# Mamba selective-scan layer followed by a chunk-per-expert gated feed-forward network

A Trainium2 kernel in raw Bass, and a series of changes to it. Each change is traced through the code, then its result is given.

The kernel cuts the sequence into E chunks of TC = 512 tokens, and each iteration scans one chunk while it prepares the next and runs the output projection and expert of the one before. In each of Q = 32 tiles, `bu` on GpSimd or the vector engine, or `feed` at the start of chunk 0, writes the input products into one of four `ring` slots, the scalar engine writes exponentials into two `ebank` banks, and the vector engine scans in place. TensorE transposes, projects and contracts into shared banks whose owners are planned in `PLACE`, with `full` and `free` semaphores for filling and reading. Most other order comes from `Event` semaphores, whose waits turn a chunk and an index into a running count. In the last chunk, tiles from QH = 16 on are halved in time so that the expert's first half can start early.

## The inputs

The reference program's inputs, by name, type and shape:

~~~text
L0_attn_x: float32 [1, 4096, 256]
L0_attn_rms_w: float32 [256]
L0_attn_W_in: float32 [256, 1024]
L0_attn_conv_w: float32 [512, 1, 4]
L0_attn_conv_b: float32 [512]
L0_attn_W_x: float32 [512, 544]
L0_attn_W_dt: float32 [512, 512]
L0_attn_A_log: float32 [512, 16]
L0_attn_W_out: float32 [512, 256]
L0_ffn_w1: float32 [8, 256, 704]
L0_ffn_w3: float32 [8, 256, 704]
L0_ffn_w2: float32 [8, 704, 256]
~~~

## The kernel

This version passes the check below. Parts that the changes do not touch are left out, as marked.

~~~python
import concourse.bass as bass
from concourse import mybir
from contextlib import ExitStack
f32 = mybir.dt.float32
bf16 = mybir.dt.bfloat16
ALU = mybir.AluOpType
ACT = mybir.ActivationFunctionType
def mamba_moe_layer(nc, x, rms_w, W_in, conv_w, conv_b, W_x, W_dt, A_log, W_out, w1, w3, w2, out):
    T, D = x.shape[1], x.shape[2]
    DI, N = A_log.shape
    TAPS = conv_w.shape[2]
    E, _, FF = w1.shape
    P = 128
    TC = T // E
    NT = TC // P
    KD = D // P
    ND = DI // P
    HALO = TAPS - 1
    NG = 2
    GPD = N // NG
    Q = ND * GPD
    NS = Q * NG
    RING = 4
    HC = 4
    LAG = 3
    AHEAD = 3
    SG = 4
    SQ = SG // NG
    POOL_BU = (1, 4, 7, 10, 11, 14, 17, 18, 21, 22, 23, 24, 27, 29)
    DVE_BU = tuple(q for q in range(Q) if q not in POOL_BU)
    POOL_BU_0 = (1, 2, 6, 8, 12, 13, 18, 19, 22, 23, 28, 30)
    DVE_BU_0 = tuple(q for q in range(Q) if q not in POOL_BU_0)
    POOL_BU_E = (1, 4, 7, 8, 10, 11, 14, 16, 19, 20, 21, 23, 25, 26, 29)
    DVE_BU_E = tuple(q for q in range(Q) if q not in POOL_BU_E)
    QH = Q // 2
    HF = TC // 2
    SN = 2 * NG
    LAG_E = 2
    SWITCH = 24
    FT = FF // P
    FR = FF - FT * P
    W = 2 * N
    assert FR * 2 == P and Q % RING == 0 and Q % HC == 0 and TC == 512 and GPD * NG == N and N % SG == 0
    EPS = 1e-5
    ctx = ExitStack()
    with ctx:
        def sb(name, shape, dt=f32):
            return ctx.enter_context(nc.sbuf_tensor(name, shape, dt))
        def pb(name):
            return ctx.enter_context(nc.psum_tensor(name, [P, TC], f32))
        def sem(name):
            return ctx.enter_context(nc.semaphore(name))
# ... lines 53 to 91 left out
        wc_kept = nc.dram_tensor("wc_kept", [P, ND * DI], f32, kind="Internal")
        bc_kept = nc.dram_tensor("bc_kept", [W, TC], f32, kind="Internal")
# ... lines 94 to 101 left out
        NB = len(gbank)
        PLAN = [
# ... lines 104 to 114 left out
        SETUP = [
# ... lines 116 to 119 left out
        FIRST = [
# ... lines 121 to 127 left out
            (20, "front", "DT", 0, 23.5), (21, "scan", "YT", 1, 23.2), (25, "front", "DT", 1, 29.2), (26, "front", "DT", 2, 26.5),
            (27, "front", "DT", 3, 32.4), (29, "scan", "YT", 2, 31.4), (31, "next", "XT", 0, 31.5)]
        FINAL = [
            (3, "back", "YT", 3, 4.4), (4, "back", "M", 0, 8.9), (4, "back", "M", 1, 8.7), (10, "back", "OXT", 0, 10.9),
            (11, "back", "GATE", 0, 13.2), (12, "scan", "YT", 0, 12.9), (12, "back", "GATE", 1, 13.4), (13, "back", "GATE", 2, 14.2),
            (13, "back", "GATE", 3, 14.4), (14, "back", "GATE", 4, 15.2), (14, "back", "TAIL", 0, 16.9), (14, "back", "UP", 0, 16.3),
            (16, "back", "UP", 1, 16.6), (17, "back", "UP", 2, 17.3), (17, "back", "UP", 3, 17.6), (18, "back", "UP", 4, 18.4), (18, "scan", "YT", 1, 19.4),
            (19, "back", "DOWN", 0, 22.9), (20, "back", "DOWN", 1, 23.9), (21, "ahead", "M", 0, 28.9),
            (23, "ahead", "YH", 0, 24.4), (25, "ahead", "YH", 1, 26.2), (26, "ahead", "M", 1, 40.0), (28, "ahead", "OXH", 0, 28.6),
            (28, "ahead", "GT", 0, 29.6), (29, "ahead", "GT", 1, 30.5), (30, "ahead", "YH", 2, 30.9), (30, "ahead", "GT", 2, 31.4),
            (31, "ahead", "UH", 0, 31.9), (31, "ahead", "UH", 1, 34.2)]
        LAST = [
            (0, "back", "UH", 2, 3.2), (2, "back", "YH", 3, 2.9), (4, "back", "DN", 0, 9.0), (6, "back", "OXH", 1, 7.0),
            (7, "back", "DN", 1, 9.2), (8, "back", "GT", 5, 9.6), (8, "back", "UH", 5, 9.8), (9, "back", "GT", 3, 10.2),
            (10, "back", "UH", 3, 11.0), (11, "back", "GT", 4, 11.5), (12, "back", "UH", 4, 12.8), (13, "back", "DN", 2, 14.0),
            (14, "back", "DN", 3, 15.0)]
        BANKS = {"XT": KD, "OXT": KD}
        WHOLE = ("IN", "CV", "RES", "DT", "GATE", "UP", "TAIL", "YT", "XT", "OXT", "M", "DOWN", "OXH")
        PLACE, made, used = {}, [0] * NB, [""] * NB
        out_at = [-100.0] * NB
        def here(part, i):
            if part in ("late", "late x"):
                return i == 0, -1
# ... lines 151 to 178 left out
        def has_scan(i):
            return 0 <= i < E
# ... lines 181 to 184 left out
        def wait_full(e, i, name, k):
            b, n = PLACE[i, name, k]
            e.wait_ge(full[b], n)
            return gbank[b]
        def wait_read(e, i, name, k):
            b, n = PLACE[i, name, k]
            e.wait_ge(free[b], n)
# ... lines 192 to 196 left out
        def wait_dt(e, c, d):
            wait_read(e, c - 1, "DT", d)
        def filled(ins, i, name, k):
            ins.then_inc(full[PLACE[i, name, k][0]], 1)
        def read_out(ins, i, name, k):
            ins.then_inc(free[PLACE[i, name, k][0]], 1)
        class Event:
            def __init__(self, name, number, in_first=None):
                self.sem, self.number = sem("s_" + name), number
                self.in_first = number if in_first is None else in_first
            def wait(self, e, c, j=None):
                if j is None:
                    j = self.in_first if c == 0 else self.number
                n = c * self.number + j + (self.in_first - self.number if c > 0 else 0)
                if n > 0:
                    e.wait_ge(self.sem, n)
            def by(self, ins):
                ins.then_inc(self.sem, 1)
        x_in, x1_in, w13_in, w2_in, stored, win_in, wc_in, bc_out = (Event(n, k) for n, k in (
            ("x_in", 16), ("x1_in", 16), ("w13_in", 64), ("w2_in", 32), ("stored", 16), ("win_in", 16), ("wc_in", 16), ("bc_out", 16)))
# ... lines 217 to 223 left out
        halo_ok = Event("halo_ok", 1)
        xs_ok = Event("xs_ok", ND)
        soft = Event("soft", 3 * ND)
        u_ok = Event("u_ok", ND)
        ub_ok = Event("ub_ok", ND)
        sr_ok = Event("sr_ok", 1)
        bud_ok = Event("bud_ok", len(DVE_BU), len(DVE_BU_0))
        bup_ok = Event("bup_ok", len(POOL_BU), len(POOL_BU_0))
        e_ok = Event("e_ok", NS)
        h_ok = Event("h_ok", NS)
        st_ok = Event("st_ok", Q // 2)
        ch_ok = Event("ch_ok", Q)
        y_ok = Event("y_ok", Q)
        yv_ok = Event("yv_ok", ND)
# ... lines 238 to 243 left out
        scales2 = Event("scales2", 1)
        xn2_ok = Event("xn2_ok", NT)
        silu_ok = Event("silu_ok", 3)
        def before(tiles, q):
            return sum(t < q for t in tiles)
        def pool_bu(c):
            return POOL_BU_0 if c == 0 else POOL_BU_E if c == E - 1 else POOL_BU
        def dve_bu(c):
            return DVE_BU_0 if c == 0 else DVE_BU_E if c == E - 1 else DVE_BU
        def wait_bu(e, c, q):
            if q in pool_bu(c):
                bup_ok.wait(e, c, before(pool_bu(c), q) + 1)
            else:
                bud_ok.wait(e, c, before(dve_bu(c), q) + 1)
        def wait_all_bu(e, c, q):
            bup_ok.wait(e, c, before(pool_bu(c), q))
            bud_ok.wait(e, c, before(dve_bu(c), q))
        def halved(c, q):
            return c == E - 1 and q >= QH
        def spot(c, q):
# ... lines 264 to 269 left out
        def tile_of(buf, c, q):
            tile = buf[:, q % RING, :, :]
            return tile.rearrange("p a t -> p (a t)").rearrange("p (n t) -> p n t", n=SN) if halved(c, q) else tile
        def e_of(c, j):
            if c < E - 1 or j < NG * QH:
                return ebank[j % 2][:, :]
            return ebank[j // 2 % 2][:, j % 2 * HF:(j % 2 + 1) * HF]
        def tile_before(c, q, by):
            return (c, q - by) if q >= by else (c - 1, q - by + Q)
        s_small, s_wx_in, s_wdt_in, s_wout_in = sem("s_small"), sem("s_wx_in"), sem("s_wdt_in"), sem("s_wout_in")
        s_id, s_rwl, s_tap = sem("s_id"), sem("s_rwl"), sem("s_tap")
        s_cd = sem("s_cd")
        s_an = sem("s_an")
# ... lines 283 to 295 left out
        staged = w_a[:, 0:2 * HF].rearrange("p (f t) -> p f t", f=2)
        staged_tail = w_a[FR:P, 2 * HF:3 * HF]
        def summed(c):
            return xin if c == E - 1 else x1
        def normed(c):
            return x1 if c == E - 1 else xn2
        POOL_CONSTS = 10
        spare = (ubank, ybank, *ebank)
        FED = 2
        block = ctx.enter_context(nc.Block())
        def rows(t, c):
            return t[0, bass.ds(c * TC, TC), :].rearrange("(b p) d -> p b d", p=P)
        def run(table, table0, final, last, group, always=False):
            for i in range(E + 1):
                on = {"next": (has_next(i), i + 2, i), "front": (has_front(i), i + 1, i),
# ... lines 311 to 319 left out
        def _(e):
# ... lines 321 to 324 left out
            def load_w13(c):
                for j, w in enumerate((w1, w3)):
                    src = w[bass.ds(c, 1), :, :].rearrange("a (k p) f -> p (a k) f", p=P)
                    e.dma_start(w13[:, :, j, :], src[:, :, 0:FT * P]).then_inc(w13_in.sem, 16)
                    e.dma_start(w13t[:, :, j * FR:(j + 1) * FR], src[:, :, FT * P:FF]).then_inc(w13_in.sem, 16)
            def load_w2(c):
                e.dma_start(w2s[:, 0:FT, :], w2[bass.ds(c, 1), 0:FT * P, :].rearrange("a (k p) d -> p (a k) d", p=P)).then_inc(w2_in.sem, 16)
                e.dma_start(w2s[P - FR:P, FT:FT + 1, :], w2[bass.ds(c, 1), FT * P:FF, :].rearrange("a p d -> p a d")).then_inc(w2_in.sem, 16)
            def load_win():
                e.dma_start(win[:, :, :], W_in.rearrange("(k p) n -> p k n", p=P)).then_inc(win_in.sem, 16)
# ... lines 335 to 349 left out
            wait_read(e, -1, "BC", 0)
            e.dma_start(bc_kept[:, :], bc_s).then_inc(bc_out.sem, 16)
            load_b(0, 1)
            load_c(0, 0)
# ... lines 354 to 366 left out
            def iteration(i):
# ... lines 368 to 386 left out
                if has_back(i) and i < E:
                    if i == E - 1:
                        wait_full(e, i, "OXT", KD - 1)
                        load_x1(i)
                    wait_full(e, i, "UP", FT - 1)
                    load_w13(i)
                if has_front(i):
# ... lines 394 to 402 left out
                if has_back(i):
                    wait_full(e, i, "DOWN", NT // 2 - 1)
                    load_w2(i)
                    wait_read(e, i, "DOWN", NT // 2 - 1)
                    e.dma_start(rows(out, i - 1), x1[:, :, :]).then_inc(stored.sem, 16)
                if has_front(i):
# ... lines 409 to 420 left out
        def _(e):
            made = [0]
            def step(ins):
                made[0] += 1
                ins.then_inc(s_id, 1)
                e.wait_ge(s_id, made[0])
# ... lines 427 to 429 left out
            for n, value in enumerate((EPS, EPS * EPS)):
                step(e.memset(consts[:, n, :], value))
            step(e.memset(state[:, :, :], 0.0))
            step(e.memset(st[:, :, :, :], 0.0))
            step(e.memset(taken[:, :], 0.0))
            step(e.memset(hb[W:FR, FT, :], 0.0))
            step(e.memset(hb[FR:P, FT, :], 0.0))
            step(e.memset(w2s[0:FR, FT, :], 0.0))
            assert made[0] == POOL_CONSTS
            def front(c, i):
                roots.wait(e, c, 4)
                xn_ok.wait(e, c - 1)
                x1a_ok.wait(e, c - 3)
                mine = st[:, c % 3, :, :]
                scales.by(e.tensor_tensor(mine[:, 3:7:3, :], mine[:, 4:8:3, :], mine[:, 2, :].unsqueeze(1).broadcast_to([P, 2, NT]), ALU.mult))
            def u_of(d):
                def job(c, i):
                    wait_dt(e, c, d)
                    xs_ok.wait(e, c)
                    ub_ok.wait(e, c - 1, d + 1)
                    u_ok.by(e.tensor_tensor(u[:, d, :], dt_[:, d, :], xs[:, d, :], ALU.mult))
                return job
            def bu(c, q):
                d, n, many, tok = spot(c, q)
                u_ok.wait(e, c, d + 1)
                if d == 0 or (c, d) == (0, 1):
                    b_in[n // SG].wait(e, c)
                if c == 0 and before(POOL_BU_0, q) == before(POOL_BU_0, FED):
                    bup_ok.wait(e, 0, before(POOL_BU_0, FED))
                cb, qb = tile_before(c, q, RING)
                ch_ok.wait(e, cb, qb + 1)
                st_ok.wait(e, cb, qb // 2 + 1)
                bup_ok.by(e.tensor_tensor(tile_of(ring, c, q), b_all[:, n:n + many, tok],
                                          u[:, d, tok].unsqueeze(1).broadcast_to([P, many, tok.stop - tok.start]), ALU.mult))
# ... lines 464 to 477 left out
            def back(c, i):
                roots2.wait(e, c)
                xn2_ok.wait(e, c - 1)
                scales2.by(e.tensor_tensor(st2[:, 3, :], st2[:, 2, :], st2[:, 1, :], ALU.mult))
            front(0, -2)
# ... lines 483 to 492 left out
        def _(e):
# ... lines 494 to 531 left out
            def feed(q, n):
                u_ok.wait(e, 0, 1)
                bank = wait_full(e, -1, "SEL", q * NG + n)
                read_out(e.tensor_tensor(ring[:, q, n, :], bank[:, :], u[:, 0, :], ALU.mult), -1, "SEL", q * NG + n)
# ... lines 536 to 557 left out
            def dt_of(d):
                def job(c, i):
                    soft.wait(e, c, 3 * (d + 1))
                    e_ok.wait(e, c - 1, GPD * NG * (d + 1))
                    u_ok.wait(e, c - 1, d + 1)
                    bank = wait_full(e, i, "DT", d)
                    read_out(e.scalar_tensor_tensor(dt_[:, d, :], bank[:, :], 0.0, xpre[:, d, HALO:HALO + TC], ALU.max, ALU.add), i, "DT", d)
                return job
            def bu(c, q):
                d, n, many, tok = spot(c, q)
                ub_ok.wait(e, c, (ND // 2 + tok.start // HF if halved(c, q) else d) + 1)
                if d == 0 or (c, d) == (0, 1):
                    b_in[n // SG].wait(e, c)
                cb, qb = tile_before(c, q, RING)
                ch_ok.wait(e, cb, qb + 1)
                st_ok.wait(e, cb, qb // 2 + 1)
                ub = ubank[:, (d - ND // 2) * HF:(d - ND // 2 + 1) * HF] if halved(c, q) else ubank[:, :]
                bud_ok.by(e.tensor_tensor(tile_of(ring, c, q), b_all[:, n:n + many, tok],
                                          ub.unsqueeze(1).broadcast_to([P, many, tok.stop - tok.start]), ALU.mult))
            def group(c, q):
# ... lines 578 to 584 left out
                for n in range(many):
                    j = scans(c, q) + n
                    if c == 0 and q == 0:
                        feed(q, n)
                    if c == 0 and q < FED:
                        wait_read(e, -1, "SEL", j)
                    e_ok.wait(e, c, j + 2 - j % 2 if halved(c, q) else j + 1)
                    row = tile_of(ring, c, q)[:, n, :]
                    first = d * N + n0 + n
                    h_ok.by(e.tensor_tensor_scan(row, e_of(c, j), row, initial=all_states[:, first:first + 1],
                                                 op0=ALU.mult, op1=ALU.add))
                if (c, q) == (E - 1, QH):
                    bu(c, q + 1)
                    bu(c, q + 2)
                elif q + 1 < Q and q + 1 in dve_bu(c) and (c, q) != (E - 1, QH + 1):
                    bu(c, q + 1)
                elif q + 1 == Q and has_scan(c + 1):
                    bu(c + 1, 0)
            def gated(d):
                def job(c, i):
                    bank = wait_full(e, i, "YT", d)
                    sr_ok.wait(e, c)
                    mine = sres[c % 2][:, d, :]
                    read_out(e.tensor_tensor(mine, bank[:, :], mine, ALU.mult), i, "YT", d)
                return job
            def m_stats(c, i):
                stats2.wait(e, c - 1)
                scales2.wait(e, c - 1)
                for b in range(NT):
                    bank = wait_full(e, i, "M", b // 2)
                    last = e.bn_stats(bn2[:, b, :], bank[:, b % 2 * D:(b % 2 + 1) * D])
                bn2_ok.by(last)
                bn2_ok.wait(e, c)
                take()
                for b in range(NT):
                    last = e.bn_aggr(mv2[:, b, :], bn2[:, b, :])
                stats2.by(last)
            def last_c(c, i):
                q = Q - 1
                d, n, many, tok = spot(c, q)
                h_ok.wait(e, c, scans(c, q) + many)
                y_ok.wait(e, c, q + 1 - HC)
                e.tensor_tensor(tile_of(hc, c, q)[:, NG:, :], tile_of(ring, c, q)[:, NG:, :], c_all[:, n + NG:n + many, tok], ALU.mult).then_inc(s_hc, 1)
            def gated_half(g):
                def job(c, i):
                    bank = wait_full(e, i, "YH", g)
                    sr_ok.wait(e, c)
                    mine = sres[c % 2][:, ND // 2 + g % 2, g // 2 * HF:(g // 2 + 1) * HF]
                    read_out(e.tensor_tensor(mine, bank[:, 0:HF], mine, ALU.mult), i, "YH", g)
                return job
            def stats_half(h):
# ... lines 636 to 645 left out
                return job
            def ahead_hidden(c, i):
                e.wait_ge(s_si, 2)
                wait_read(e, i, "GT", 2)
                tail = hb[FR:P, FT, 0:HF]
                e.tensor_tensor(tail, tail, staged_tail, ALU.mult).then_inc(s_hd, 1)
                wait_read(e, i, "UH", 0)
                e.tensor_tensor(hb[:, 0:2, 0:HF], hb[:, 0:2, 0:HF], staged, ALU.mult).then_inc(s_hd, 1)
            def up_half(i, k, f, many, h):
                bank, mine = wait_full(e, i, "UH", k), hb[:, f:f + many, h * HF:(h + 1) * HF]
                read_out(e.tensor_tensor(mine, mine, bank[:, 0:many * HF].rearrange("p (f t) -> p f t", f=many), ALU.mult), i, "UH", k)
            def normal_last(c, i):
                e.wait_ge(s_rth[1], 3)
                e.tensor_tensor(st2[:, 3, 2:4], st2[:, 2, 2:4], st2[:, 1, 2:4], ALU.mult).then_inc(s_sch[1], 1)
                stored.wait(e, c - 1)
                e.wait_ge(s_sch[1], 1)
                bank = gbank[PLACE[i, "M", 1][0]]
                for b in range(2, NT):
                    e.tensor_scalar(normed(c)[:, b, :], bank[:, (b - 2) * D:(b - 1) * D], st2[:, 1, b:b + 1], st2[:, 3, b:b + 1],
                                    ALU.mult, ALU.add).then_inc(s_xnh[1], 1)
            def turned_last(c, i):
                bank = wait_full(e, i, "OXH", 1)
                read_out(e.tensor_copy(xT[:, :, HF:TC], bank[:, :].rearrange("p (k t) -> p k t", k=KD)), i, "OXH", 1)
            def add_rows(i, b):
# ... lines 670 to 672 left out
            def finish(c, i):
                add_rows(i, 0)
                add_rows(i, 1)
                e.wait_ge(s_si, 4)
                bank, tail = wait_full(e, i, "GT", 5), hb[FR:P, FT, HF:TC]
                read_out(e.tensor_tensor(tail, tail, bank[FR:P, HF:TC], ALU.mult), i, "GT", 5)
                up_half(i, 5, 4, 1, 1)
                wait_read(e, i, "GT", 3)
                up_half(i, 3, 0, 2, 1)
                wait_read(e, i, "GT", 4)
                up_half(i, 4, 2, 2, 1)
                add_rows(i, 2)
                add_rows(i, 3)
            def hidden(f):
                def job(c, i):
                    silu_ok.wait(e, c, 2)
                    bank = wait_full(e, i, "UP", f)
                    read_out(e.tensor_tensor(hb[:, f, :], hb[:, f, :], bank[:, :], ALU.mult), i, "UP", f)
                return job
            def hidden_tail(c, i):
                silu_ok.wait(e, c, 3)
                bank = wait_full(e, i, "TAIL", 0)
                read_out(e.tensor_tensor(hb[FR:P, FT, :], hb[FR:P, FT, :], bank[FR:P, :], ALU.mult), i, "TAIL", 0)
            e.wait_ge(s_id, POOL_CONSTS)
            x_stats(0, -2)
            normal_first()
# ... lines 699 to 708 left out
                     (20, "back", hidden_tail), (21, "back", hidden(2)), (22, "back", hidden(3)), (23, "back", hidden(4)),
                     (26, "front", dt_of(1)), (27, "front", dt_of(2)), (30, "scan", gated(2)),
                     (30, "front", dt_of(ND - 1))]
            table0 = [(0, "late", fed), (4, "late", dt_of(1)), (5, "late", dt_of(2)), (9, "late", dt_of(3)),
                      (19, "next", x_stats), (19, "scan", gated(0)), (23, "scan", gated(1)), (27, "front", dt_of(0)),
                      (27, "front", dt_of(1)), (29, "front", dt_of(2)), (30, "scan", gated(2)), (30, "front", dt_of(ND - 1))]
            final = [(4, "back", gated(ND - 1)), (7, "back", m_stats), (12, "scan", gated(0)), (16, "back", hidden(0)),
                     (16, "back", hidden(1)), (16, "back", hidden_tail), (17, "back", hidden(2)), (17, "back", hidden(3)),
                     (18, "back", hidden(4)), (19, "scan", gated(1)), (24, "ahead", gated_half(0)), (25, "ahead", gated_half(1)),
                     (26, "ahead", stats_half(0)), (30, "ahead", gated_half(2))]
            last = [(1, "back", last_c), (1, "back", ahead_hidden), (1, "back", gated_half(3)), (2, "back", lambda c, i: up_half(i, 1, 2, 2, 0)),
                    (2, "back", lambda c, i: up_half(i, 2, 4, 1, 0)),
                    (2, "back", stats_half(1)), (6, "back", normal_last), (6, "back", turned_last), (7, "back", finish)]
            run(table, table0, final, last, group)
        @block.scalar
        def _(e):
            LOG_EXP = "natural_log_exp_and_others"
            e.dma_start(rw[:, :], rms_w.rearrange("(d p) -> p d", p=P), allow_slow_non_contiguous=True).then_inc(s_rwl, 16)
            e.dma_start(cw[:, :, :], conv_w.rearrange("(d p) a k -> p d (a k)", p=P)).then_inc(s_cw_in, 16)
            e.dma_start(cb[:, :], conv_b.rearrange("(d p) -> p d", p=P), allow_slow_non_contiguous=True).then_inc(s_small, 16)
            e.dma_start(a_neg[:, :, :], A_log.rearrange("(d p) n -> p d n", p=P)).then_inc(s_small, 16)
            e.preload_act_table_set(LOG_EXP)
            e.wait_ge(s_id, POOL_CONSTS)
            def group(c, q):
                d, n0, many, tok = spot(c, q)
                wait_dt(e, c, d)
                for n in range(many):
                    j = scans(c, q) + n
                    h_ok.wait(e, c, j - 1 if not halved(c, q) or j == NG * QH else j - j % 2 - 2)
                    e_ok.by(e.activation(e_of(c, j), dt_[:, d, tok], ACT.Exp, scale=a_neg[:, d, n0 + n:n0 + n + 1]))
                if q % 2 == 0 and (q > 0 or c > 0):
# ... lines 740 to 754 left out
            def u_half(c, h):
                u_ok.wait(e, c, ND)
                bud_ok.wait(e, c, before(dve_bu(c), QH + h * GPD))
                ub_ok.by(e.activation(ubank[:, :].rearrange("p (d t) -> p d t", d=ND // 2), u[:, ND // 2:ND, h * HF:(h + 1) * HF], ACT.Copy))
            def u_bank(c, d):
                u_ok.wait(e, c, d + 1)
                bud_ok.wait(e, c, before(dve_bu(c), d * GPD))
                ub_ok.by(e.activation(ubank[:, :], u[:, d, :], ACT.Copy))
            def move(name, k, i, dst, scale=1.0, src=lambda bank: bank[:, :]):
                bank = wait_full(e, i, name, k)
                read_out(e.activation(dst, src(bank), ACT.Copy, scale=scale), i, name, k)
# ... lines 766 to 778 left out
                def job(c, i):
                    scales.wait(e, c)
                    for b in bs:
                        xn_ok.by(e.activation(xin[:, b, :], xin[:, b, :], ACT.Identity,
                                              bias=st[:, c % 3, 3, b:b + 1], scale=st[:, c % 3, 4, b:b + 1]))
                return job
            normal = normal_rows(*range(NT))
            def turned(name):
                def job(c, i):
                    for k in range(KD):
                        move(name, k, i, xT[:, k, :], rw[:, k:k + 1] if name == "XT" else 1.0)
                return job
            def before_conv(*ds):
                def job(c, i):
                    for d in ds:
                        if c > 0:
                            wait_dt(e, c - 1, d)
                        bank = wait_full(e, i, "IN", d)
                        e.activation(xpre[:, d, HALO:HALO + TC], bank[:, :], ACT.Copy)
                        read_out(e.activation(bank[:, :], bank[:, :], ACT.Copy, scale=cw[:, d, HALO:TAPS]), i, "IN", d)
                return job
            def convolved(d):
                def job(c, i):
                    u_ok.wait(e, c - 1, d + 1)
                    move("CV", d, i, xs[:, d, :])
                return job
            def res(*ds):
                def job(c, i):
                    if has_back(i):
                        wait_full(e, i, "M", NT // 2 - 1)
                    for d in ds:
                        move("RES", d, i, sres[c % 2][:, d, :])
# ... lines 811 to 838 left out
            def y_read(d):
                def job(c, i):
                    y_ok.wait(e, c, GPD * (d + 1))
                    if d > 0:
                        wait_full(e, c, "YT", d - 1)
                    elif c > 0:
                        wait_full(e, c, "YT", ND - 1)
                    yv_ok.by(e.activation(yt[:, :], ybank[:, :], ACT.Copy))
                return job
            def softplus(d):
                def job(c, i):
                    raw, part = wait_full(e, i, "DT", d), xpre[:, d, HALO:HALO + TC]
                    soft.by(e.activation(part, raw[:, :], ACT.Abs))
                    soft.wait(e, c, 3 * d + 1)
                    soft.by(e.activation(part, part, ACT.Exp, scale=-1.0))
                    soft.wait(e, c, 3 * d + 2)
                    soft.by(e.activation(part, part, ACT.Ln, bias=1.0))
# ... lines 856 to 862 left out
                def job(c, i):
                    bank, two = wait_full(e, i, "WC", h), slice(2 * h - 2, 2 * h)
                    read_out(e.activation(wc_first[:, two, 2 * P:DI], bank[:, :].rearrange("p (k n) -> p k n", k=2), ACT.Copy), i, "WC", h)
                return job
            def residual(*ts):
                def job(c, i):
                    x1_in.wait(e, c)
                    scales.wait(e, c)
                    for t in ts:
                        residual_rows(c, i, t)
                return job
# ... lines 874 to 879 left out
            def y_half(g):
                def job(c, i):
                    y_ok.wait(e, c, QH + N // SN * (g + 1))
                    if g < 2:
                        wait_full(e, c, "YT", 1)
                    else:
                        wait_full(e, i, "YH", g - 2)
                    two = slice(g % 2 * HF, (g % 2 + 1) * HF)
                    yv_ok.by(e.activation(yt[:, two], ybank[:, two], ACT.Copy))
                return job
# ... lines 890 to 927 left out
            def ahead_gates(*ks):
                def job(c, i):
                    for k in ks:
                        move("GT", k, i, hb[:, 2 * k:2 * k + 2, 0:HF], src=pair)
                return job
# ... lines 933 to 969 left out
            def down_on(t):
                def job(c, i):
                    xn2_ok.wait(e, c)
                    bank = wait_free(e, i, "DOWN", t)
                    pre_ok.by(e.activation(bank[:, :].rearrange("p (b d) -> p b d", b=2), x1[:, 2 * t:2 * t + 2, :], ACT.Copy))
                return job
            def down_out(t):
                def job(c, i):
                    pre_ok.wait(e, c, t + 1)
                    bank = wait_full(e, i, "DOWN", t)
                    read_out(e.activation(x1[:, 2 * t:2 * t + 2, :], bank[:, :].rearrange("p (b d) -> p b d", b=2), ACT.Copy), i, "DOWN", t)
                return job
            def gate(*fs):
                def job(c, i):
                    for f in fs:
                        move("GATE", f, i, hb[:, f, :])
                return job
# ... lines 987 to 1041 left out
                     (27, "scan", y_read(2)), (28, "next", normal_rows(0, 1)), (29, "next", normal_rows(2, 3)), (30, "front", softplus(ND - 1)),
                     (31, "next", turned("XT"))]
            table += [(24, "back", down_on(0)), (26, "back", down_on(1)), (29, "back", down_out(0)),
                      (31, "back", down_out(1))]
            final = [(2, "back", y_read(ND - 1)), (4, "back", residual(0, 1)), (8, "back", rooted2), (8, "back", m_copy), (8, "back", scaled2), (9, "back", normal2),
                     (10, "scan", y_read(0)), (10, "back", turned("OXT")), (13, "back", gate(0, 1)), (14, "back", gate(2, 3)),
                     (15, "back", gate(4)), (15, "back", tails), (16, "back", gate_silus), (16, "scan", y_read(1)), (19, "back", down_on(0)),
                     (20, "back", down_on(1)), (21, "ahead", residual(0)), (22, "back", down_out(0)), (23, "ahead", y_half(0)),
                     (23, "back", down_out(1)), (25, "ahead", y_half(1)), (26, "ahead", residual(1)), (27, "ahead", ahead_normal),
                     (28, "ahead", ahead_turned), (29, "ahead", y_half(2)), (29, "ahead", ahead_gates(0)),
                     (30, "ahead", ahead_gates(1)), (31, "ahead", ahead_gate_tail), (31, "ahead", ahead_up)]
            last = [(0, "back", ahead_silus), (1, "back", y_half(3)), (3, "back", scales_last), (5, "back", silus_last)]
            table0 = [(1, "late", wc_first_part), (2, "scan", first_u), (2, "late", wc_rest(1)), (4, "late", softplus(1)),
                      (4, "late", wc_rest(2)), (5, "late x", normal), (5, "late", softplus(2)), (7, "late", softplus(3)),
                      (10, "late", res(0, 1)), (11, "late", res(2, 3)), (11, "late x", turned("XT")), (13, "scan", y_read(0)),
# ... lines 1057 to 1064 left out
        def _(e):
            def product(out_ap, terms):
                for n, (a, b) in enumerate(terms):
                    last = e.matmul(out_ap, a, b, start=(n == 0), stop=(n == len(terms) - 1))
                return last
            def cols(n):
                return slice(n * P, (n + 1) * P)
            def turn_block(bank, b, src):
# ... lines 1073 to 1078 left out
            def weights_x(*js):
                e.wait_ge(s_id, POOL_CONSTS)
                e.wait_ge(s_wx_in, 16)
                for j in js:
# ... lines 1083 to 1092 left out
                def job(c, i):
                    bank = wait_free(e, -1, "WC", h)
                    ks, n = (range(ND), slice(P, 2 * P)) if h == 0 else (range(2 * h - 2, 2 * h), slice(2 * P, DI))
                    for j, k in enumerate(ks):
                        wide = n.stop - n.start
                        last = product(bank[:, j * wide:(j + 1) * wide], [(wxT[:, m, cols(k)], wdt_ld[:, m, n]) for m in range(ND)])
                    filled(last, -1, "WC", h)
                return job
            def spread(n):
                if n == 0:
                    wait_read(e, -1, "BC", 0)
                bank = wait_free(e, -1, "SEL", n)
                filled(e.matmul(bank[:, :], ident[:, n:n + 1].broadcast_to([P, P]), hb[:, FT, :], start=True, stop=True), -1, "SEL", n)
            def due(i, q):
                if i < E - 1 or (i == E - 1 and q < SWITCH):
                    return [tile_before(i, q, LAG)]
                if i == E:
                    return [(E - 1, Q - LAG_E + q)] if q < LAG_E else []
                return [(i, t) for t in range(q - (LAG if q == SWITCH else LAG_E), q - LAG_E + 1)]
# ... lines 1112 to 1143 left out
            def y_turn(d):
                def job(c, i):
                    yv_ok.wait(e, c, d + 1)
                    bank = wait_free(e, i, "YT", d)
                    for b in range(NT):
                        last = turn_block(bank, b, yt[:, cols(b)])
                    filled(last, i, "YT", d)
                return job
            def y_half(g):
                def job(c, i):
                    yv_ok.wait(e, c, ND // 2 + g + 1)
                    bank = wait_free(e, i, "YH", g)
                    for b in range(2):
                        last = e.matmul(bank[:, cols(b)], yt[:, cols(g % 2 * 2 + b)], ident[:, :], is_transpose=True,
                                        start=(b == 0), stop=(b == 1), skip_group_check=True)
                    filled(last, i, "YH", g)
                return job
            def back_part(t, *ks):
                def job(c, i):
                    e.wait_ge(s_wout_in, 16)
                    x1a_ok.wait(e, c, 2 * t + 2)
                    bank = gbank[PLACE[i, "M", t][0]]
                    for k in ks:
                        wait_read(e, i if k == ND - 1 else c, "YT", k)
                        for b in range(2):
                            last = e.matmul(bank[:, b * D:(b + 1) * D], sres[c % 2][:, k, cols(2 * t + b)], wout[:, k, :],
                                            start=False, stop=(k == ND - 1), skip_group_check=True)
                    if ND - 1 in ks:
                        filled(last, i, "M", t)
                return job
            def project_part(t, *ks):
                def job(c, i):
                    e.wait_ge(s_wout_in, 16)
                    x1a_ok.wait(e, c, 2 * t + 2)
                    bank = gbank[PLACE[i, "M", t][0]]
                    for k in ks:
                        if k < ND // 2:
                            wait_read(e, c, "YT", k)
                        else:
                            wait_read(e, i, "YH", 2 * t + k - ND // 2)
                        for b in range(2):
                            last = e.matmul(bank[:, b * D:(b + 1) * D], sres[c % 2][:, k, cols(2 * t + b)], wout[:, k, :],
                                            start=False, stop=(k == ND - 1), skip_group_check=True)
                    if ND - 1 in ks:
                        filled(last, i, "M", t)
                return job
            def turn_half(h):
                def job(c, i):
                    bank = wait_free(e, i, "OXH", h)
                    for b in range(2):
                        e.wait_ge(s_xnh[h], b + 1)
                        for k in range(KD):
                            last = e.matmul(bank[:, (2 * k + b) * P:(2 * k + b + 1) * P], normed(c)[:, 2 * h + b, cols(k)], ident[:, :],
                                            is_transpose=True, start=(b == 0 and k == 0), stop=(b == 1 and k == KD - 1), skip_group_check=True)
                    filled(last, i, "OXH", h)
                return job
            def expand_half(name, j):
                def job(c, i):
                    h, k0 = j // 3, j % 3
                    w13_in.wait(e, c)
                    wait_read(e, i, "OXH", h)
                    bank = wait_free(e, i, name, j)
                    blocks = [w13[:, :, int(name == "UH"), cols(f)] for f in range(2 * k0, min(2 * k0 + 2, FT))]
# ... lines 1207 to 1214 left out
            def contract_last(b):
                def job(c, i):
                    bank, tok = wait_free(e, i, "DN", b), cols(b)
                    w2_in.wait(e, c)
                    order = (*range(FT), FT) if b < 2 else (FT, FT - 1, 0, 1, 2, 3)
# ... lines 1220 to 1235 left out
                def job(c, i):
                    done.wait(e, c)
                    for k in range(KD):
                        bank = wait_free(e, i, name, k)
                        for b in range(NT):
                            last = turn_block(bank, b, src[:, b, cols(k)])
                        filled(last, i, name, k)
# ... lines 1243 to 1257 left out
                def job(c, i):
                    wait_read(e, i, "IN", d)
                    if c == 1 and d == 0:
                        e.wait_ge(s_cd, ND * (TAPS - 1))
                    bank = gbank[PLACE[i, "CV", d][0]]
                    filled(add_on(bank[:, :], [(cdiag[:, d, k, :], xpre[:, d, k:k + TC]) for k in range(TAPS - 1)]), i, "CV", d)
# ... lines 1264 to 1287 left out
                def job(c, i):
                    e.wait_ge(s_wout_in, 16)
                    wait_read(e, i, "YT", ND - 1)
                    x1a_ok.wait(e, c, 2 * t + 2)
                    bank = gbank[PLACE[i, "M", t][0]]
                    for b in range(2):
                        last = add_on(bank[:, b * D:(b + 1) * D], [(sres[c % 2][:, k, cols(2 * t + b)], wout[:, k, :]) for k in range(ND)])
                    filled(last, i, "M", t)
                return job
            def expand(name, f):
                def job(c, i):
                    if (name, f) == ("GATE", 0):
                        w13_in.wait(e, c)
                        for k in range(KD):
                            wait_read(e, i, "OXT", k)
                    bank = wait_free(e, i, name, f)
                    filled(product(bank[:, :], [(w13[:, k, int(name == "UP"), cols(f)], xT[:, k, :]) for k in range(KD)]), i, name, f)
# ... lines 1305 to 1308 left out
            def contract(t):
                def job(c, i):
                    w2_in.wait(e, c)
                    wait_read(e, i, "TAIL", 0)
                    if t == 0:
                        wait_read(e, i, "UP", FT - 1)
                    pre_ok.wait(e, c, t + 1)
                    half(gbank[PLACE[i, "DOWN", t][0]], 2 * t)
# ... lines 1317 to 1321 left out
            def contract_on(t):
                def job(c, i):
                    filled(half(gbank[PLACE[i, "DOWN", t][0]], 2 * t + 1), i, "DOWN", t)
                return job
# ... lines 1326 to 1353 left out
            weights_rest(0)(0, -1)
            weights_rest(1)(0, -1)
            jobs.update({"YH": y_half, "OXH": turn_half, "GT": lambda j: expand_half("GT", j), "UH": lambda j: expand_half("UH", j),
                         "DN": contract_last})
            table = [(at + 1 + k if name == "M" else at + 1 if name == "DOWN" else at, part, jobs[name](k)) for at, part, name, k, _ in PLAN]
            table += [(26, "back", contract_on(0)), (28, "back", contract_on(1))]
            final = [(at + 1 if name == "DOWN" else at, part, jobs[name](k))
                     for at, part, name, k, _ in FINAL if name != "M"]
            final += [(4, "back", back_part(0, 0, 1, 2)), (4, "back", back_part(1, 0, 1, 2)), (5, "back", back_part(0, 3)), (5, "back", back_part(1, 3))]
            final += [(20, "back", contract_on(0)), (22, "back", contract_on(1)), (22, "ahead", project_part(0, 0, 1)),
                      (25, "ahead", project_part(0, 2)), (25, "ahead", project_part(0, 3)), (26, "ahead", project_part(1, 0, 1)),
                      (31, "ahead", project_part(1, 2))]
            last = []
            for at, _, name, k, _ in LAST:
                if (name, k) == ("DN", 0):
                    last.append((3, "back", project_part(1, 3)))
                last.append((at, "back", jobs[name](k)))
            table0 = [(at, part, jobs[name](k)) for at, part, name, k, _ in FIRST]
            run(table, table0, final, last, group, always=True)
_INS = ["L0_attn_x", "L0_attn_rms_w", "L0_attn_W_in", "L0_attn_conv_w", "L0_attn_conv_b", "L0_attn_W_x", "L0_attn_W_dt",
        "L0_attn_A_log", "L0_attn_W_out", "L0_ffn_w1", "L0_ffn_w3", "L0_ffn_w2"]
def kernel(**inputs):
# ... lines 1376 to 1381 left out
    for name in _INS:
        a = _np.ascontiguousarray(inputs[name])
        arrays[f"in_{name}_dram"] = a
        args.append(nc.dram_tensor(f"in_{name}_dram", a.shape, _mybir.dt.from_np(a.dtype), kind="ExternalInput").ap())
    shape = inputs["L0_attn_x"].shape
    args.append(nc.dram_tensor("out_dram", shape, f32, kind="ExternalOutput").ap())
# ... lines 1388 to 1391 left out
~~~

## The check

Each version is built for the chip and then run in the instruction-level simulator with its race detector on. The run must end, and the outputs must be finite and agree with the reference within bounds. A version can fail by a data race (a PSUM bank conflict among them), a semaphore race, a deadlock, NaN or inf, wrong values, a read of memory that it has not written, or a refusal by the build. The simulator fills memory that was never written with NaN and refuses most reads of bytes that still belong to an earlier tile.

## Change 1, to the kernel above

~~~diff
--- before.py
+++ after.py
@@ -28,9 +28,11 @@
     SQ = SG // NG
     POOL_BU = (1, 4, 7, 10, 11, 14, 17, 18, 21, 22, 23, 24, 27, 29)
     DVE_BU = tuple(q for q in range(Q) if q not in POOL_BU)
+    POOL_BU_1 = tuple(q for q in POOL_BU if q != 10)
+    DVE_BU_1 = tuple(q for q in range(Q) if q not in POOL_BU_1)
     POOL_BU_0 = (1, 2, 6, 8, 12, 13, 18, 19, 22, 23, 28, 30)
     DVE_BU_0 = tuple(q for q in range(Q) if q not in POOL_BU_0)
-    POOL_BU_E = (1, 4, 7, 8, 10, 11, 14, 16, 19, 20, 21, 23, 25, 26, 29)
+    POOL_BU_E = (1, 4, 7, 8, 11, 14, 16, 19, 20, 21, 23, 25, 26, 29)
     DVE_BU_E = tuple(q for q in range(Q) if q not in POOL_BU_E)
     QH = Q // 2
     HF = TC // 2
@@ -247,9 +249,9 @@
         def before(tiles, q):
             return sum(t < q for t in tiles)
         def pool_bu(c):
-            return POOL_BU_0 if c == 0 else POOL_BU_E if c == E - 1 else POOL_BU
+            return POOL_BU_0 if c == 0 else POOL_BU_1 if c == 1 else POOL_BU_E if c == E - 1 else POOL_BU
         def dve_bu(c):
-            return DVE_BU_0 if c == 0 else DVE_BU_E if c == E - 1 else DVE_BU
+            return DVE_BU_0 if c == 0 else DVE_BU_1 if c == 1 else DVE_BU_E if c == E - 1 else DVE_BU
         def wait_bu(e, c, q):
             if q in pool_bu(c):
                 bup_ok.wait(e, c, before(pool_bu(c), q) + 1)
@@ -593,10 +595,10 @@
                     first = d * N + n0 + n
                     h_ok.by(e.tensor_tensor_scan(row, e_of(c, j), row, initial=all_states[:, first:first + 1],
                                                  op0=ALU.mult, op1=ALU.add))
-                if (c, q) == (E - 1, QH):
+                if (c, q) in ((1, 8), (E - 1, QH)):
                     bu(c, q + 1)
                     bu(c, q + 2)
-                elif q + 1 < Q and q + 1 in dve_bu(c) and (c, q) != (E - 1, QH + 1):
+                elif q + 1 < Q and q + 1 in dve_bu(c) and (c, q) not in ((1, 9), (E - 1, QH + 1)):
                     bu(c, q + 1)
                 elif q + 1 == Q and has_scan(c + 1):
                     bu(c + 1, 0)
@@ -1045,9 +1047,9 @@
                       (31, "back", down_out(1))]
             final = [(2, "back", y_read(ND - 1)), (4, "back", residual(0, 1)), (8, "back", rooted2), (8, "back", m_copy), (8, "back", scaled2), (9, "back", normal2),
                      (10, "scan", y_read(0)), (10, "back", turned("OXT")), (13, "back", gate(0, 1)), (14, "back", gate(2, 3)),
-                     (15, "back", gate(4)), (15, "back", tails), (16, "back", gate_silus), (16, "scan", y_read(1)), (19, "back", down_on(0)),
+                     (15, "back", gate(4)), (15, "back", tails), (16, "back", gate_silus), (17, "scan", y_read(1)), (18, "back", down_on(0)),
                      (20, "back", down_on(1)), (21, "ahead", residual(0)), (22, "back", down_out(0)), (23, "ahead", y_half(0)),
-                     (23, "back", down_out(1)), (25, "ahead", y_half(1)), (26, "ahead", residual(1)), (27, "ahead", ahead_normal),
+                     (24, "back", down_out(1)), (25, "ahead", y_half(1)), (26, "ahead", residual(1)), (27, "ahead", ahead_normal),
                      (28, "ahead", ahead_turned), (29, "ahead", y_half(2)), (29, "ahead", ahead_gates(0)),
                      (30, "ahead", ahead_gates(1)), (31, "ahead", ahead_gate_tail), (31, "ahead", ahead_up)]
             last = [(0, "back", ahead_silus), (1, "back", y_half(3)), (3, "back", scales_last), (5, "back", silus_last)]
~~~

The change moves tile 10's `bu` from GpSimd to the vector engine in chunk 1 and in the last chunk, and shifts `y_read(1)`, `down_on(0)` and `down_out(1)` by a step. Two things are to be checked: whether the early `bu(1, 10)` waits only for ring releases that need no later vector work, and whether `bud_ok` and `bup_ok` waits count what each chunk increments.

`bu(1, 9)` and `bu(1, 10)` now stand behind the scans of tile 8. `bu(1, 10)` waits on `ch_ok` and `st_ok` for tile 10 - RING = 6, counts 7 and 4 of the chunk, so for tiles 6 and 7, whose scans are earlier on the vector queue. `(1, 9)` is excluded afterwards, so tile 10 is issued once. This place holds.

`bud_ok` has `number` 18 and `in_first` 20, so after the first chunk `wait` asks for `c * 18 + j + 2`. The vector engine gives 20 increments in chunk 0 and, by `DVE_BU_1`, 19 in chunk 1, together 39. `u_bank(2, 0)` passes `before(dve_bu(2), 0)` = 0 and waits for 38. The 39th belongs to `bu(1, 31)`, which reads `ubank[:, :]`. The scalar engine may overwrite `ubank` during that read.

`bup_ok` errs the other way, 12 + 13 = 25 increments against 26 assumed before chunk 2. Waits for tiles of chunk 2 and later meet that, after the unguarded overwrite at the start of chunk 2.

Verdict: it fails with a data race.

Result: the version failed with a data race.

~~~text
PsumBankConflict: PSUM bank conflict (core 0): Activation WRITE(ubank) and the earlier DVE READ(ubank) both use PSUM bank 0, partitions 0-31, and nothing orders them: the earlier instruction is DVE instruction #274 and engine Activation is only synchronized with DVE instructions through #273. Two engines may not access one 2048-byte PSUM bank within the same 32-partition quadrant at the same time, reads included and whether or not their bytes overlap (here partitions 0-127 on DVE and 0-127 on Activation): the bank is one single-ported RAM per partition and the hardware does not arbitrate. On trn2 the NEFF runs to completion and NRT reports TRAINIUM_NC_ERROR_TYPE_PSUM_COLLISION (NRT_EXEC_COMPLETED_WITH_ERR, code 1004), a colliding read can return corrupted data and a colliding Activation or DVE write is mostly dropped; measured for every pairing of a PE write, an Activation read or write and a DVE read or write in one block, clean across quadrants and across banks. Order the two with a semaphore wait, or put them on different banks. (neuron-cc's scheduler fences such pairs, in a pass concourse does not run; Tile serializes the accesses to each PSUM bank.)
[cut]
~~~

## Change 2, to the kernel above

~~~diff
--- before.py
+++ after.py
@@ -588,15 +588,12 @@
                         feed(q, n)
                     if c == 0 and q < FED:
                         wait_read(e, -1, "SEL", j)
-                    e_ok.wait(e, c, j + 2 - j % 2 if halved(c, q) else j + 1)
+                    e_ok.wait(e, c, j + 1)
                     row = tile_of(ring, c, q)[:, n, :]
                     first = d * N + n0 + n
                     h_ok.by(e.tensor_tensor_scan(row, e_of(c, j), row, initial=all_states[:, first:first + 1],
                                                  op0=ALU.mult, op1=ALU.add))
-                if (c, q) == (E - 1, QH):
-                    bu(c, q + 1)
-                    bu(c, q + 2)
-                elif q + 1 < Q and q + 1 in dve_bu(c) and (c, q) != (E - 1, QH + 1):
+                if q + 1 < Q and q + 1 in dve_bu(c):
                     bu(c, q + 1)
                 elif q + 1 == Q and has_scan(c + 1):
                     bu(c + 1, 0)
~~~

The change makes every scan wait on `e_ok` for its own exponential alone, and issues the last chunk's `bu` after `QH` one tile at a time. Two things are to be checked: whether a halved scan never reads an `ebank` bank while the scalar engine writes its other half, and whether each tile in `dve_bu(E - 1)` is still issued exactly once before its scan.

In the halved tiles `e_of` takes `ebank[j // 2 % 2]`, so j = 32 (`NG * QH`) and j = 33 share `ebank[0]`, in columns 0:256 and 256:512. Exponential 33 waits on `h_ok` for `j - j % 2 - 2` = 30 scans, which does not include scan 32. Scan 32 now waits on `e_ok` for j + 1 = 33 exponentials, and exponential 33 is the 34th.

So the vector engine may read the left half while the scalar engine writes the right half. The 512 fp32 columns are one 2 KiB bank. The Trainium skill's page "PSUM — Partial Sum Buffer" says that two engines on one bank and quadrant collide even at disjoint columns, and that the hardware raises an error instead of arbitrating. The first halved pair breaks the rule.

At the other place, `dve_bu(E - 1)` contains 17 and 18. The plain branch issues 17 behind tile 16's scans and 18 behind tile 17's, each once and ahead of its own scans, so that place holds.

Verdict: it fails with a data race.

Result: the version failed with a data race.

~~~text
PsumBankConflict: PSUM bank conflict (core 0): DVE READ(ebank0) and the earlier Activation WRITE(ebank0) both use PSUM bank 2, partitions 0-31, and nothing orders them: the earlier instruction is Activation instruction #1215 and engine DVE is only synchronized with Activation instructions through #1214. Two engines may not access one 2048-byte PSUM bank within the same 32-partition quadrant at the same time, reads included and whether or not their bytes overlap (here partitions 0-127 on Activation and 0-127 on DVE): the bank is one single-ported RAM per partition and the hardware does not arbitrate. On trn2 the NEFF runs to completion and NRT reports TRAINIUM_NC_ERROR_TYPE_PSUM_COLLISION (NRT_EXEC_COMPLETED_WITH_ERR, code 1004), a colliding read can return corrupted data and a colliding Activation or DVE write is mostly dropped; measured for every pairing of a PE write, an Activation read or write and a DVE read or write in one block, clean across quadrants and across banks. Order the two with a semaphore wait, or put them on different banks. (neuron-cc's scheduler fences such pairs, in a pass concourse does not run; Tile serializes the accesses to each PSUM bank.)
[cut]
~~~

## Change 3, to the kernel above

~~~diff
--- before.py
+++ after.py
@@ -28,9 +28,11 @@
     SQ = SG // NG
     POOL_BU = (1, 4, 7, 10, 11, 14, 17, 18, 21, 22, 23, 24, 27, 29)
     DVE_BU = tuple(q for q in range(Q) if q not in POOL_BU)
+    POOL_BU_1 = tuple(q for q in POOL_BU if q != 10)
+    DVE_BU_1 = tuple(q for q in range(Q) if q not in POOL_BU_1)
     POOL_BU_0 = (1, 2, 6, 8, 12, 13, 18, 19, 22, 23, 28, 30)
     DVE_BU_0 = tuple(q for q in range(Q) if q not in POOL_BU_0)
-    POOL_BU_E = (1, 4, 7, 8, 10, 11, 14, 16, 19, 20, 21, 23, 25, 26, 29)
+    POOL_BU_E = (1, 4, 7, 8, 11, 14, 16, 19, 20, 21, 23, 25, 26, 29)
     DVE_BU_E = tuple(q for q in range(Q) if q not in POOL_BU_E)
     QH = Q // 2
     HF = TC // 2
@@ -201,13 +203,14 @@
         def read_out(ins, i, name, k):
             ins.then_inc(free[PLACE[i, name, k][0]], 1)
         class Event:
-            def __init__(self, name, number, in_first=None):
+            def __init__(self, name, number, in_first=None, in_second=None):
                 self.sem, self.number = sem("s_" + name), number
                 self.in_first = number if in_first is None else in_first
+                self.in_second = number if in_second is None else in_second
             def wait(self, e, c, j=None):
                 if j is None:
                     j = self.in_first if c == 0 else self.number
-                n = c * self.number + j + (self.in_first - self.number if c > 0 else 0)
+                n = c * self.number + j + (self.in_first - self.number if c > 0 else 0) + (self.in_second - self.number if c > 1 else 0)
                 if n > 0:
                     e.wait_ge(self.sem, n)
             def by(self, ins):
@@ -227,8 +230,8 @@
         u_ok = Event("u_ok", ND)
         ub_ok = Event("ub_ok", ND)
         sr_ok = Event("sr_ok", 1)
-        bud_ok = Event("bud_ok", len(DVE_BU), len(DVE_BU_0))
-        bup_ok = Event("bup_ok", len(POOL_BU), len(POOL_BU_0))
+        bud_ok = Event("bud_ok", len(DVE_BU), len(DVE_BU_0), len(DVE_BU_1))
+        bup_ok = Event("bup_ok", len(POOL_BU), len(POOL_BU_0), len(POOL_BU_1))
         e_ok = Event("e_ok", NS)
         h_ok = Event("h_ok", NS)
         st_ok = Event("st_ok", Q // 2)
@@ -247,9 +250,9 @@
         def before(tiles, q):
             return sum(t < q for t in tiles)
         def pool_bu(c):
-            return POOL_BU_0 if c == 0 else POOL_BU_E if c == E - 1 else POOL_BU
+            return POOL_BU_0 if c == 0 else POOL_BU_1 if c == 1 else POOL_BU_E if c == E - 1 else POOL_BU
         def dve_bu(c):
-            return DVE_BU_0 if c == 0 else DVE_BU_E if c == E - 1 else DVE_BU
+            return DVE_BU_0 if c == 0 else DVE_BU_1 if c == 1 else DVE_BU_E if c == E - 1 else DVE_BU
         def wait_bu(e, c, q):
             if q in pool_bu(c):
                 bup_ok.wait(e, c, before(pool_bu(c), q) + 1)
@@ -273,7 +276,7 @@
         def e_of(c, j):
             if c < E - 1 or j < NG * QH:
                 return ebank[j % 2][:, :]
-            return ebank[j // 2 % 2][:, j % 2 * HF:(j % 2 + 1) * HF]
+            return ebank[j % 2][:, 0:HF]
         def tile_before(c, q, by):
             return (c, q - by) if q >= by else (c - 1, q - by + Q)
         s_small, s_wx_in, s_wdt_in, s_wout_in = sem("s_small"), sem("s_wx_in"), sem("s_wdt_in"), sem("s_wout_in")
@@ -299,7 +302,7 @@
             return xin if c == E - 1 else x1
         def normed(c):
             return x1 if c == E - 1 else xn2
-        POOL_CONSTS = 10
+        POOL_CONSTS = 9
         spare = (ubank, ybank, *ebank)
         FED = 2
         block = ctx.enter_context(nc.Block())
@@ -433,7 +436,6 @@
             step(e.memset(st[:, :, :, :], 0.0))
             step(e.memset(taken[:, :], 0.0))
             step(e.memset(hb[W:FR, FT, :], 0.0))
-            step(e.memset(hb[FR:P, FT, :], 0.0))
             step(e.memset(w2s[0:FR, FT, :], 0.0))
             assert made[0] == POOL_CONSTS
             def front(c, i):
@@ -593,10 +595,10 @@
                     first = d * N + n0 + n
                     h_ok.by(e.tensor_tensor_scan(row, e_of(c, j), row, initial=all_states[:, first:first + 1],
                                                  op0=ALU.mult, op1=ALU.add))
-                if (c, q) == (E - 1, QH):
+                if (c, q) in ((1, 8), (E - 1, QH)):
                     bu(c, q + 1)
                     bu(c, q + 2)
-                elif q + 1 < Q and q + 1 in dve_bu(c) and (c, q) != (E - 1, QH + 1):
+                elif q + 1 < Q and q + 1 in dve_bu(c) and (c, q) not in ((1, 9), (E - 1, QH + 1)):
                     bu(c, q + 1)
                 elif q + 1 == Q and has_scan(c + 1):
                     bu(c + 1, 0)
@@ -1045,9 +1047,9 @@
                       (31, "back", down_out(1))]
             final = [(2, "back", y_read(ND - 1)), (4, "back", residual(0, 1)), (8, "back", rooted2), (8, "back", m_copy), (8, "back", scaled2), (9, "back", normal2),
                      (10, "scan", y_read(0)), (10, "back", turned("OXT")), (13, "back", gate(0, 1)), (14, "back", gate(2, 3)),
-                     (15, "back", gate(4)), (15, "back", tails), (16, "back", gate_silus), (16, "scan", y_read(1)), (19, "back", down_on(0)),
+                     (15, "back", gate(4)), (15, "back", tails), (16, "back", gate_silus), (17, "scan", y_read(1)), (18, "back", down_on(0)),
                      (20, "back", down_on(1)), (21, "ahead", residual(0)), (22, "back", down_out(0)), (23, "ahead", y_half(0)),
-                     (23, "back", down_out(1)), (25, "ahead", y_half(1)), (26, "ahead", residual(1)), (27, "ahead", ahead_normal),
+                     (24, "back", down_out(1)), (25, "ahead", y_half(1)), (26, "ahead", residual(1)), (27, "ahead", ahead_normal),
                      (28, "ahead", ahead_turned), (29, "ahead", y_half(2)), (29, "ahead", ahead_gates(0)),
                      (30, "ahead", ahead_gates(1)), (31, "ahead", ahead_gate_tail), (31, "ahead", ahead_up)]
             last = [(0, "back", ahead_silus), (1, "back", y_half(3)), (3, "back", scales_last), (5, "back", silus_last)]
~~~

The change moves tile 10's `bu` to the vector engine in two chunks with matching `Event` counts, gives each halved exponential its own `ebank`, and drops one `hb` memset. Two things are to be checked: whether the `h_ok` wait before each halved exponential covers the scan still reading that `ebank`, and whether every `hb[:, FT, :]` partition that `spread` reads has been written.

Halved exponentials now alternate banks: j = 33 writes `ebank[1]`, last read by scan 31, and j = 34 writes `ebank[0]`, last read by scan 32. Their `h_ok` waits remain `j - j % 2 - 2`, so 30 and 32; exponential 32, ahead of 33, waits for 31. Scan 31 is the 32nd increment and scan 32 the 33rd. Neither reader is covered, a fault of the last chunk's second half.

FR is 64 and W is 32. GpSimd still clears `hb[W:FR, FT, :]`, partitions 32 to 63, but the line for `hb[FR:P, FT, :]`, partitions 64 to 127, is gone, and `POOL_CONSTS` falls with it. `spread` multiplies `ident[:, n:n + 1].broadcast_to([P, P])` by `hb[:, FT, :]`, so it contracts all 128 partitions. A zero weight does not excuse the read, since zero times NaN is NaN.

`spread` fills the `SEL` banks that `feed` uses for tile 0 of chunk 0, while jobs such as `hidden_tail` touch those rows later, in "back" and "ahead" work. The unwritten half is read long before the last chunk's `ebank` fault.

Verdict: it reads memory that it has not written, or goes out of bounds.

Result: the version read memory that it had not written, or went out of bounds.

~~~text
RuntimeError: Attempt to read data for sbuf tensor hb (id: 19) accessed memory that's partially uninitialized
~~~

## Change 4, to the kernel above

~~~diff
--- before.py
+++ after.py
@@ -1102,7 +1102,7 @@
                 if n == 0:
                     wait_read(e, -1, "BC", 0)
                 bank = wait_free(e, -1, "SEL", n)
-                filled(e.matmul(bank[:, :], ident[:, n:n + 1].broadcast_to([P, P]), hb[:, FT, :], start=True, stop=True), -1, "SEL", n)
+                filled(e.matmul(bank[:, :], ident[0:W, n:n + 1].broadcast_to([W, P]), bc_s, start=True, stop=True), -1, "SEL", n)
             def due(i, q):
                 if i < E - 1 or (i == E - 1 and q < SWITCH):
                     return [tile_before(i, q, LAG)]
@@ -1158,19 +1158,6 @@
                                         start=(b == 0), stop=(b == 1), skip_group_check=True)
                     filled(last, i, "YH", g)
                 return job
-            def back_part(t, *ks):
-                def job(c, i):
-                    e.wait_ge(s_wout_in, 16)
-                    x1a_ok.wait(e, c, 2 * t + 2)
-                    bank = gbank[PLACE[i, "M", t][0]]
-                    for k in ks:
-                        wait_read(e, i if k == ND - 1 else c, "YT", k)
-                        for b in range(2):
-                            last = e.matmul(bank[:, b * D:(b + 1) * D], sres[c % 2][:, k, cols(2 * t + b)], wout[:, k, :],
-                                            start=False, stop=(k == ND - 1), skip_group_check=True)
-                    if ND - 1 in ks:
-                        filled(last, i, "M", t)
-                return job
             def project_part(t, *ks):
                 def job(c, i):
                     e.wait_ge(s_wout_in, 16)
@@ -1357,11 +1344,10 @@
                          "DN": contract_last})
             table = [(at + 1 + k if name == "M" else at + 1 if name == "DOWN" else at, part, jobs[name](k)) for at, part, name, k, _ in PLAN]
             table += [(26, "back", contract_on(0)), (28, "back", contract_on(1))]
-            final = [(at + 1 if name == "DOWN" else at, part, jobs[name](k))
-                     for at, part, name, k, _ in FINAL if name != "M"]
-            final += [(4, "back", back_part(0, 0, 1, 2)), (4, "back", back_part(1, 0, 1, 2)), (5, "back", back_part(0, 3)), (5, "back", back_part(1, 3))]
+            final = [(at + 1 + k if name == "M" else at + 1 if name == "DOWN" else at, part, jobs[name](k))
+                     for at, part, name, k, _ in FINAL if (part, name) != ("ahead", "M")]
             final += [(20, "back", contract_on(0)), (22, "back", contract_on(1)), (22, "ahead", project_part(0, 0, 1)),
-                      (25, "ahead", project_part(0, 2)), (25, "ahead", project_part(0, 3)), (26, "ahead", project_part(1, 0, 1)),
+                      (24, "ahead", project_part(0, 2)), (25, "ahead", project_part(0, 3)), (27, "ahead", project_part(1, 0, 1)),
                       (31, "ahead", project_part(1, 2))]
             last = []
             for at, _, name, k, _ in LAST:
~~~

The change contracts `spread` over the `W` rows of `bc_s`, replaces `back_part` with the regular `M` job, and moves two `project_part` steps. Two things are to be checked: whether `bc_s` holds every row that a `SEL` matmul must select, and whether the `YT` and `YH` reads awaited before the `M` matmuls cover their `sres` operands without a circular wait.

`feed` and the scans of tiles below `FED` = 2 use `SEL` 0 to 3. `bc_s` is copied to `bc_kept[:, :]`, shaped `[W, TC]`, so it has 32 rows. Column n of `ident[0:W, ...]` is 1 in row n alone, so every output partition receives row n. `spread` waits for the read of `BC` 0, the same wait that precedes the DMA out of `bc_s`. GpSimd clears `hb[:, FT, :]` from row `W` on, so the old product also drew its values from the first 32 rows after that wait. The selection is complete.

The "back" `M` jobs run at `at + 1 + k`, steps 5 and 6. They wait for `gated(ND - 1)`, vector step 4; the lower blocks' "scan" jobs, such as `gated(2)` at step 30, belong to the iteration before, and the Trainium skill's PSUM page calls that queue strict FIFO. `x1a_ok` comes from `residual(0, 1)`, scalar step 4. The chain `y_read(3)`, turn, `gated(3)` takes steps 2, 3 and 4, and `m_stats` follows at 7.

`project_part(0, 2)` at 24 waits for `YH` 0, filled at 23 and gated at 24. `project_part(1, 0, 1)` at 27 follows `gated(0)` and `gated(1)`, steps 12 and 19, and `residual(1)`, step 26. No wait points forward.

Verdict: it passes the check.

Result: the version passed the check.

## Change 5, to the kernel above

~~~diff
--- before.py
+++ after.py
@@ -619,6 +619,10 @@
                 for b in range(NT):
                     last = e.bn_aggr(mv2[:, b, :], bn2[:, b, :])
                 stats2.by(last)
+            def scaled2(c, i):
+                roots2.wait(e, c)
+                xn2_ok.wait(e, c - 1)
+                scales2.by(e.tensor_tensor(st2[:, 3, :], st2[:, 2, :], st2[:, 1, :], ALU.mult))
             def last_c(c, i):
                 q = Q - 1
                 d, n, many, tok = spot(c, q)
@@ -651,6 +655,7 @@
                 e.tensor_tensor(tail, tail, staged_tail, ALU.mult).then_inc(s_hd, 1)
                 wait_read(e, i, "UH", 0)
                 e.tensor_tensor(hb[:, 0:2, 0:HF], hb[:, 0:2, 0:HF], staged, ALU.mult).then_inc(s_hd, 1)
+                up_half(i, 1, 2, 2, 0)
             def up_half(i, k, f, many, h):
                 bank, mine = wait_full(e, i, "UH", k), hb[:, f:f + many, h * HF:(h + 1) * HF]
                 read_out(e.tensor_tensor(mine, mine, bank[:, 0:many * HF].rearrange("p (f t) -> p f t", f=many), ALU.mult), i, "UH", k)
@@ -712,12 +717,11 @@
             table0 = [(0, "late", fed), (4, "late", dt_of(1)), (5, "late", dt_of(2)), (9, "late", dt_of(3)),
                       (19, "next", x_stats), (19, "scan", gated(0)), (23, "scan", gated(1)), (27, "front", dt_of(0)),
                       (27, "front", dt_of(1)), (29, "front", dt_of(2)), (30, "scan", gated(2)), (30, "front", dt_of(ND - 1))]
-            final = [(4, "back", gated(ND - 1)), (7, "back", m_stats), (12, "scan", gated(0)), (16, "back", hidden(0)),
-                     (16, "back", hidden(1)), (16, "back", hidden_tail), (17, "back", hidden(2)), (17, "back", hidden(3)),
-                     (18, "back", hidden(4)), (19, "scan", gated(1)), (24, "ahead", gated_half(0)), (25, "ahead", gated_half(1)),
+            final = [(4, "back", gated(ND - 1)), (7, "back", m_stats), (8, "back", scaled2), (12, "scan", gated(0)), (16, "back", hidden(0)),
+                     (16, "back", hidden(1)), (16, "back", hidden_tail), (17, "back", hidden(2)), (18, "back", hidden(3)),
+                     (19, "back", hidden(4)), (20, "scan", gated(1)), (23, "ahead", gated_half(0)), (25, "ahead", gated_half(1)),
                      (26, "ahead", stats_half(0)), (30, "ahead", gated_half(2))]
-            last = [(1, "back", last_c), (1, "back", ahead_hidden), (1, "back", gated_half(3)), (2, "back", lambda c, i: up_half(i, 1, 2, 2, 0)),
-                    (2, "back", lambda c, i: up_half(i, 2, 4, 1, 0)),
+            last = [(1, "back", last_c), (1, "back", ahead_hidden), (1, "back", gated_half(3)), (2, "back", lambda c, i: up_half(i, 2, 4, 1, 0)),
                     (2, "back", stats_half(1)), (6, "back", normal_last), (6, "back", turned_last), (7, "back", finish)]
             run(table, table0, final, last, group)
         @block.scalar
~~~

The change adds a vector `scaled2` to `final`, moves `up_half` for `UH` 1 into `ahead_hidden`, and shifts several vector jobs by a step. Two things are to be checked: whether one engine alone writes `st2[:, 3, :]` and increments `scales2` in the last chunk, and whether `UH` 1 and its `hb` gates are ready without needing `gated_half(3)`, which now follows.

The new vector `scaled2` writes `st2[:, 3, :]` and increments `scales2`, an `Event` of one increment per chunk. The diff removes no writer. The scalar engine's `final` keeps `rooted2`, `m_copy` and its own `scaled2` at step 8, ahead of `normal2` at step 9, so this chunk's scale row is already written there.

The vector job waits for `roots2` of the chunk and `xn2_ok` of the chunk before. The roots are the input of the scaling, and on the scalar queue `scaled2` stands behind `rooted2` and `m_copy`. Neither wait covers that later scalar write, so the scalar and vector engines write `st2[:, 3, :]` with nothing ordering them.

At the other place, `FINAL` fills `UH` 1 at step 31, while `LAST` fills `YH` 3, which `gated_half(3)` reads, at step 2 of the next iteration. `UH` 1 therefore cannot need `gated_half(3)`. `ahead_hidden` opens with `e.wait_ge(s_si, 2)`, still ahead of the moved `up_half`. That place holds, but the doubled writer remains.

Verdict: it fails with a data race.

Result: the version failed with a data race.

~~~text
RaceCondition: Single-core race (core 0)
WRITE(st2) without proper synchronization with prior op WRITE(st2) which is Activation instruction #1179, but this WRITE is only synchronized with Activation instructions through #1176.
Prior Instruction I-7577 : ACT Activation wait:S[s_roots2]>=21 out=[dt.float32@st2_set+12:[[16, 128], [1, 1]]] in=[dt.float32@st2_set+8:[[16, 128], [1, 1]], 0, dt.float32@st2_set+4:[[16, 128], [1, 1]], 0] func=ActivationFunctionType.Copy 
Current Instruction I-4526 : DVE TensorTensor wait:S[s_xn2_ok]>=24 out=[dt.float32@st2_set+12:[[16, 128], [1, 4]]] in=[dt.float32@st2_set+8:[[16, 128], [1, 4]], dt.float32@st2_set+4:[[16, 128], [1, 4]]] op=AluOpType.mult  update:S[s_scales2]++1
~~~
